# A change to a kernel

A Trainium2 kernel in raw Bass. Each change is traced through the code before it is run; then its result is given, and at the end why.

## The inputs

From the reference program:

~~~python
kernel_name = 'mk_vit_tower_cls_d1_tok_img768_r4_82b0e2'
~~~

The reference program's inputs, by name, type and shape:

~~~text
x: float32 [16, 3, 96, 96]
cls_tok: float32 [1, 1, 192]
L0_tok_ln_gamma: float32 [3840]
L0_tok_ln_beta: float32 [3840]
L0_tok_W: float32 [3840, 192]
L0_tok_b: float32 [192]
L0_attn_qkv_w: float32 [576, 192]
L0_attn_qkv_b: float32 [576]
L0_attn_proj_w: float32 [192, 192]
L0_attn_proj_b: float32 [192]
L0_ffn_in_weight: float32 [768, 192]
L0_ffn_in_bias: float32 [768]
L0_ffn_out_weight: float32 [768, 192]
~~~

## The kernel

This version passes the check below. Parts that the changes do not touch are left out, as marked.

~~~python
from contextlib import ExitStack
import concourse.bass as bass
from concourse import mybir
F32 = mybir.dt.float32
I32 = mybir.dt.int32
ALU = mybir.AluOpType
ACT = mybir.ActivationFunctionType
AX = mybir.AxisListType
NIMG, CH, IMG, PS = 16, 3, 96, 16
GR = IMG // PS
ROWS = NIMG * GR
N = GR * GR + 1
T = NIMG * N
HID, HALF = 192, 96
NH, D = 12, 16
NSH = 5
FEAT = PS * PS * CH * NSH
NCHUNK = 2 * CH + 2
FFN = 768
NF = FFN // 128
NT = -(-T // 128)
TILES = [(128 * i, min(128, T - 128 * i)) for i in range(NT)]
NPAIR = NIMG // 2
PP = 64 + N
G3 = 3 * N
VW = D + 1
TH = T // 2
EPS = 1e-5
NORM_EPS = 1e-12
ROOT_GUESS = 0x5f3759df
SCALE = float(D) ** -0.5
SIM_SCALE = 10.0
LAST_PAIR = [(t0 + n - 1) // (2 * N) for t0, n in TILES]
SIM0 = NPAIR + 2
Y_STEP = [p + 4 for p in LAST_PAIR]
YT_STEP = [s + 2 for s in Y_STEP]
Y2_STEP = [SIM0 + p + 4 for p in LAST_PAIR]
HT_STEP = [s + 1 if k < 3 else s + 2 for k, s in enumerate(Y2_STEP)]
STEPS = HT_STEP[-1] + 1
GROUPS = [(0, 3, 0), (3, 6, 1), (6, 10, 2), (10, NIMG, 4)]
MASK_STEP = [YT_STEP[k] + 1 for _, _, k in GROUPS]
UP_BANKS, DOWN_BANKS = (2, 5, 0), (1, 3, 4, 6, 7)
WI_STEP, WI_BANK = (9, 9, 11), (5, 2, 5)
UP_AT = {STEPS - 4: (0, 1), STEPS - 3: (2, 3), STEPS - 2: (4,), STEPS - 1: (5,)}
EARLY = NPAIR // 2
MASKED = [(half, hd) for hd in range(6) for half in range(2)]
KCH = [128] * (2 * CH) + [HALF, HALF]
LAST_TILE = [(2 * N * (p + 1) - 1) // 128 for p in range(NPAIR)]
def output_of(step, lag):
    m = step - lag
    if 0 <= m < NPAIR:
        return m
    if SIM0 <= m < SIM0 + NPAIR:
        return m - SIM0 + NPAIR
    return None
def vit(nc, x, cls_tok, gamma, beta, W, b_tok, qkv_w, qkv_b, proj_w, proj_b, in_w, in_b, out_w, out):
    with ExitStack() as ctx:
        def sb(name, shape):
            return ctx.enter_context(nc.sbuf_tensor(name, shape, F32))
        def sem(name):
            return ctx.enter_context(nc.semaphore(name))
        bank = [ctx.enter_context(nc.psum_tensor(f"bank{i}", [128, 512], F32)) for i in range(8)]
        X = sb("X", [ROWS, CH, PS * IMG])
        XTB = sb("XTB", [ROWS, 2, CH, IMG])
        XTBR = sb("XTBR", [ROWS, GR, 2 * CH, PS])
        XLR = sb("XLR", [ROWS, GR, 2, CH, PS])
        XTS = sb("XTS", [128, 2, NCHUNK, T])
        XT, XS = XTS[:, 0], XTS[:, 1]
        XR = XTS[0:ROWS, 1].rearrange("p k t -> p (k t)")[:, 0:2 * CH * GR * 128].rearrange(
            "p (k w f) -> p k w f", k=2 * CH, w=GR)
        WP = sb("WP", [128, NSH, 2, CH, HID])
        WH = sb("WH", [HALF, 2, HID])
        WE = sb("WE", [128, NCHUNK, HID + 1])
        GN = sb("GN", [128, 2, 2, NSH, CH])
        GP = sb("GP", [128, 2, 2, NSH, CH])
        GH = sb("GH", [HALF, 2, 2])
        ident = sb("ident", [128, 128])
        sh = [sb(f"sh{s}", [128, 128]) for s in range(4)]
        ZP = HALF - PS
        sel = sb("sel", [128, 6, ZP + PS + ZP])
        inv_n = sb("inv_n", [128, 1])
        R = sb("R", [4, HID])
        IND = sb("IND", [4, NIMG, N])
        neg0 = sb("neg0", [4, 128])
        g1n = sb("g1n", [128, HID])
        BASE = sb("BASE", [128, NT, HID])
# ... lines 87 to 99 left out
        hnT = sb("hnT", [HALF + 1, 2, T])
        m10 = sb("m10", [128, 1])
# ... lines 102 to 107 left out
        WQ = sb("WQ", [HALF + 1, 2, 3, HID])
        WO = sb("WO", [HALF + 1, 2, HID])
        WI = sb("WI", [HALF, 2, FFN])
        mask6 = sb("mask6", [HALF, 6])
        mask12 = sb("mask12", [G3, 4, 3])
        qT, kT = (X[:, :, :].rearrange("p c w -> p (c w)")[:, 2 * T * k:2 * T * (k + 1)]
                  .rearrange("p (h t) -> p h t", h=2) for k in range(2))
        K6 = XTS[0:HALF].rearrange("p a k t -> p (a k t)")[:, 0:2 * 6 * T].rearrange(
            "p (h q b j n) -> p h q b j n", h=2, q=2, j=3, n=N)
        VB = sb("VB", [G3, NIMG, 4 * 3, VW])
        mx = sb("mx", [PP, 2, NH])
        Pr = sb("Pr", [PP, 2, NH, N])
        PT = sb("PT", [G3, 2, 4, PP])
        ro = sb("ro", [PP, 2, NH])
        On = sb("On", [PP, 2, HID])
        OT = sb("OT", [HALF + 1, 2, T])
        ysq = sb("ysq", [128, 2, HID])
        ss = sb("ss", [128, NT, NH])
        rn = sb("rn", [128, NT, NH])
        Y = sb("Y", [128, NT, HID])
        YT = sb("YT", [HALF, 2, T])
        E1 = sb("E1", [G3, 2, 4, 2 * N])
        E2 = sb("E2", [G3, 2, 4, 2 * N])
        h2 = sb("h2", [128, NT, HID])
        bn2 = sb("bn2", [128, NT, 6])
        mv2 = sb("mv2", [128, NT, 2])
        rstd2 = sb("rstd2", [128, NT])
        hn2 = sb("hn2", [128, NT, HID])
        hn2T = sb("hn2T", [HALF, 2, T])
        hn3 = WP[0:HALF + 1].rearrange("p s e c n -> p (s e c n)")[:, 0:2 * 3 * T].rearrange(
            "p (k b j n) -> p k b j n", k=2, j=3, n=N)
        hT = WP[:, :, :, :, :].rearrange("p s e c n -> p (s e c n)")[:, 0:NF * T].rearrange("p (f t) -> p f t", f=NF)
        res = sb("res", [128, NT, HID])
        S = {}
        for name in (
            "gb_in x0_in x1_in x2_in xtb_in w0_in w1_in w2_in w3_in w4_in wh_in gh_sb rows_in qkv_in proj_in "
            "ffnw_in bias_in out_done "
            "pool_step consts_ready wzero masks_ready ones_rows xlr_ready xtb_ready xr_v xr_a xcls_zero vones_ready "
            "dve_step act_step "
            "placed_mm placed cnt_done xt_mm xt_evac_v xt_evac_a xs_a weff weff_a xs_sum sq_mm gp_own sums_mm "
            "sums_sb g1_mm g1_sb base_mm base_sb wt_mm wt_a "
            "emb_mm nvar_ready std_ready h1_ready mv_ready std1_ready rn_ready mv2_ready rstd2_ready hn_ready hnt_mm hnt_sb hn3_early hn3_late q_mm k_mm q_sb k_sb "
            "k6_v k6_a v_mm v_sb "
            "s_mm p_sub p_exp pt_mm pt_sb pv_mm on_ready ot_mm ot_sb "
            "y_mm ysq_ready ss_ready y_ready yt_mm yt_sb t6_v t6_a wo_sb wi_sb ysb_ready "
            "s2_mm e1_ready e2_ready "
            "y2_mm h2_ready hn2_ready hn2t_mm hn2t_sb up_mm gelu_done down_mm res_ready"
        ).split():
            S[name] = sem(name)
# ... lines 157 to 162 left out
        def halo_rows(v, k, side):
            if k == 0:
                return v[:, 0 if side == 0 else PS - 1, 1 + side].rearrange("r c n -> c r n")
            return v[0 if side == 0 else PS - 1, :, 3 + side].rearrange("q c n -> c q n")
        def head_rows(half, hd, b0, b1):
            return K6[:, half, hd // 3, b0:b1, hd % 3, :]
        def tokens(buf, half, b0, b1):
            return buf[:, half, N * b0:N * b1].rearrange("p (b n) -> p b n", n=N)
        def reorder(c, e):
            return (XR[:, 2 * c + e].rearrange("p w (r h) -> p w r h", h=8),
                    X[:, c, :].rearrange("p (r w h e) -> p e w r h", w=GR, h=8, e=2)[:, e])
        block = ctx.enter_context(nc.Block())
        @block.sync
        def _(sp):
# ... lines 177 to 220 left out
            for i, (t0, n) in enumerate(TILES):
                sp.wait_ge(S["res_ready"], i + 1)
                sp.dma_start(out_v[t0:t0 + n, :], res[0:n, i, :]).then_inc(S["out_done"], 16)
            sp.wait_ge(S["out_done"], 16 * NT)
        @block.gpsimd
        def _(pool):
            g = nc.gpsimd
            steps = [0]
            def link(ins):
                steps[0] += 1
                ins.then_inc(S["pool_step"], 1)
                pool.wait_ge(S["pool_step"], steps[0])
# ... lines 233 to 236 left out
            steps[0] = 6
            pool.wait_ge(S["pool_step"], 6)
            def diagonal(m, base, lo, hi):
                v = m[:, :].rearrange("p (a h) -> p a h", h=8)[:, :, lo:hi]
                return g.affine_select(out=v, in_=v, compare_op=ALU.not_equal, fill=1.0, base=-base - lo,
                                       pattern=[[-8, 16], [-1, hi - lo]], channel_multiplier=1)
# ... lines 243 to 255 left out
            g.memset(eps[:, :], EPS).then_inc(S["consts_ready"], 1)
            g.memset(m10[:, :], -SIM_SCALE).then_inc(S["consts_ready"], 1)
            g.memset(XT[:, :, :].rearrange("p k (b n) -> p k b n", n=N)[:, :, :, 0], 0.0).then_inc(S["xcls_zero"], 1)
            for c in range(CH):
                pool.wait_ge(S[f"x{c}_in"], 16)
                Xc = X[:, c, :].rearrange("p (r w) -> p w r", w=IMG)
                g.tensor_copy(XLR[:, 1:GR, 0, c, :], Xc[:, PS - 1:IMG - 1:PS, :]).then_inc(S["xlr_ready"], 1)
# ... lines 263 to 285 left out
            for n, (k, into, rows) in enumerate(((2, 0, 128), (3, 1, 128), (4, 0, 128), (5, 1, 128), (7, 6, HALF))):
                pool.wait_ge(S["xs_a"], k + 1)
                if n in (2, 3):
                    pool.wait_ge(S["xs_sum"], n - 1)
                g.tensor_tensor(XS[0:rows, into, :], XS[0:rows, into, :], XS[0:rows, k, :], ALU.add)\
                 .then_inc(S["xs_sum"], 1)
            for b in range(NIMG):
                ins = g.tensor_copy(VB[:, b, :, D], mask12[:, :, :].rearrange("p g j -> p (g j)"))
            ins.then_inc(S["vones_ready"], 1)
            pool.wait_ge(S["vones_ready"], 1)
            g.memset(hnT[HALF:HALF + 1, :, :], 1.0).then_inc(S["ones_rows"], 1)
            g.memset(OT[HALF:HALF + 1, 1, :], 1.0).then_inc(S["ones_rows"], 1)
            def inv_root(dst, src, n, width, op, floor, done):
                x, y, t = (root[0:n, q, 0:width] for q in range(3))
                link(g.tensor_scalar(x, src, floor, None, op))
                link(g.tensor_scalar(y.bitcast(I32), x.bitcast(I32), -0.5, ROOT_GUESS, ALU.mult, ALU.add))
                for k in range(3):
                    link(g.tensor_tensor(t, y, y, ALU.mult))
                    link(g.tensor_tensor(t, t, x, ALU.mult))
                    link(g.tensor_scalar(t, t, -0.5, 1.5, ALU.mult, ALU.add))
                    if k < 2:
                        link(g.tensor_tensor(y, t, y, ALU.mult))
                g.tensor_tensor(dst, t, y, ALU.mult).then_inc(done, 1)
            for k, (t0, n) in enumerate(TILES):
                pool.wait_ge(S["ss_ready"], k + 1)
                if k:
                    pool.wait_ge(S["rn_ready"], k)
                inv_root(rn[0:n, k], ss[0:n, k], n, NH, ALU.max, NORM_EPS * NORM_EPS, S["rn_ready"])
            for k, (t0, n) in enumerate(TILES):
                pool.wait_ge(S["mv2_ready"], k + 1)
                pool.wait_ge(*((S["rstd2_ready"], k) if k else (S["rn_ready"], NT)))
                inv_root(rstd2[0:n, k:k + 1], mv2[0:n, k, 1:2], n, 1, ALU.add, EPS, S["rstd2_ready"])
        @block.scalar
        def _(act):
            a = nc.scalar
            def evac_xt(k, hf):
                src = bank[2 * (k % 2) + hf][0:KCH[k], 0:3 * ROWS].rearrange("p (w h b) -> p w h b", w=3, h=GR)
                dst = XT[0:KCH[k], k, :].rearrange("p (b n) -> p n b", n=N)[:, 1:N, :]\
                    .rearrange("p (h w) b -> p w h b", w=GR)[:, 3 * hf:3 * hf + 3]
                return dst, src
# ... lines 326 to 351 left out
            act.wait_ge(S["base_mm"], 1)
            a.activation(g1n[:, :], bank[7][:, 0:HID], ACT.Copy).then_inc(S["g1_sb"], 1)
            nl = TILES[-1][1]
            a.activation(BASE[0:nl, NT - 1, :], bank[7][0:nl, HID:2 * HID], ACT.Copy).then_inc(S["base_sb"], 1)
            for q in range(2):
                act.wait_ge(S["base_mm"], q + 2)
                a.activation(BASE[:, 2 * q:2 * q + 2, :],
                             bank[6 - q][:, 0:HID * 2].rearrange("p (i n) -> p i n", i=2), ACT.Copy)\
                 .then_inc(S["base_sb"], 1)
            def std_of(dst, src, scale, done):
                a.activation(dst, src, ACT.Sqrt, bias=eps[0:dst.shape[0], :], scale=scale).then_inc(done, 1)
            act.wait_ge(S["consts_ready"], 14)
            for i in range(NT + 1):
# ... lines 365 to 386 left out
            def mask_rows(buf, half, hd, images, done):
                a.activation(head_rows(half, hd, *images), tokens(buf, half, *images), ACT.Copy, scale=mask6[:, hd:hd + 1])\
                 .then_inc(done, 1)
            def from_transposed(dst, i, src):
                t0, n = TILES[i]
                return a.activation(dst[:, :, t0:t0 + n],
                                    src[0:HALF, 0:256].rearrange("p (k t) -> p k t", k=2)[:, :, 0:n], ACT.Copy)
            for i in range(NT):
                act.wait_ge(S["hnt_mm"], i + 1)
                from_transposed(hnT[0:HALF], i, bank[i % 2]).then_inc(S["hnt_sb"], 1)
                if i == 2 or i == NT - 1:
                    th = 0 if i == 2 else 1
                    for half in range(2):
                        act.wait_ge(S["q_mm"], 2 * th + half + 1)
                        a.activation(qT[:, half, TH * th:TH * (th + 1)], bank[(5, 6, 3, 4)[2 * th + half]][0:HALF, 0:TH],
                                     ACT.Copy).then_inc(S["q_sb"], 1)
                    if th == 0:
                        act.wait_ge(S["masks_ready"], 3)
                        act.wait_ge(S["k_sb"], 2)
                        for half, hd in MASKED[8:]:
                            mask_rows(kT, half, hd, (0, NIMG // 2), S["k6_a"])
            def gelu(q):
                th, f = divmod(q, NF)
                act.wait_ge(S["up_mm"], q + 1)
                a.activation(hT[:, f, TH * th:TH * (th + 1)], bank[UP_BANKS[q % 3]][:, 0:TH], ACT.Gelu,
                             bias=inb[:, f:f + 1]).then_inc(S["gelu_done"], 1)
            WIf = WI[:, :, :].rearrange("p k f -> p (k f)")
            for i in range(STEPS):
                if 1 <= i <= NPAIR:
                    p = i - 1
                    act.wait_ge(S["pt_mm"], p + 1)
                    if p >= 2:
                        act.wait_ge(S["pv_mm"], p - 1)
                    a.activation(PT[:, p % 2], bank[2][0:G3, 0:4 * PP].rearrange("p (g t) -> p g t", g=4),
                                 ACT.Copy).then_inc(S["pt_sb"], 1)
                if i < NPAIR:
                    act.wait_ge(S["p_sub"], i + 1)
                    a.activation(Pr[:, i % 2], Pr[:, i % 2], ACT.Exp, scale=SCALE).then_inc(S["p_exp"], 1)
                if i < EARLY:
                    act.wait_ge(S["k_sb"], 4)
                    mask_rows(kT, *MASKED[8 + i], (NIMG // 2, NIMG), S["k6_a"])
                    if i < 3:
# ... lines 429 to 431 left out
                if SIM0 <= i < SIM0 + NPAIR:
                    p = i - SIM0
                    act.wait_ge(S["consts_ready"], 14)
                    act.wait_ge(S["s2_mm"], p + 1)
                    if p >= 2:
                        act.wait_ge(S["e2_ready"], p - 1)
                    a.activation(E1[:, p % 2], bank[p % 2][0:G3, 0:8 * N].rearrange("p (g t) -> p g t", g=4),
                                 ACT.Exp, bias=m10[0:G3, :], scale=SIM_SCALE).then_inc(S["e1_ready"], 1)
                for g, (b0, b1, k) in enumerate(GROUPS):
                    if i == MASK_STEP[g]:
                        act.wait_ge(S["yt_sb"], k + 1)
                        act.wait_ge(S["s_mm"], -(-b1 // 2))
                        for half, hd in MASKED[8:]:
                            mask_rows(YT, half, hd, (b0, b1), S["t6_a"])
                m = output_of(i, 3)
                if m is not None:
                    act.wait_ge(S["ot_mm"], m + 1)
                    p = m % NPAIR
                    if m >= NPAIR:
                        act.wait_ge(S["y_mm"], LAST_TILE[p] + 1)
                    a.activation(OT[0:HALF, :, 2 * N * p:2 * N * (p + 1)].rearrange("p k (b n) -> p k b n", n=N),
                                 bank[4][0:HALF, 0:256].rearrange("p (k b n) -> p k b n", k=2, b=2)[:, :, :, 0:N],
                                 ACT.Copy).then_inc(S["ot_sb"], 1)
                if i == 4:
                    act.wait_ge(S["wt_mm"], 3)
                    a.activation(inb[:, :], bank[7][:, 2 * HID:2 * HID + NF], ACT.Copy).then_inc(S["wo_sb"], 1)
                    a.activation(WO[0:HALF, :, :], bank[7][0:HALF, 0:2 * HID].rearrange("p (k n) -> p k n", k=2),
                                 ACT.Copy).then_inc(S["wo_sb"], 1)
                for k, (t0, n) in enumerate(TILES):
                    if i == YT_STEP[k]:
                        act.wait_ge(S["yt_mm"], k + 1)
                        from_transposed(YT, k, bank[7]).then_inc(S["yt_sb"], 1)
                    if i == HT_STEP[k]:
                        act.wait_ge(S["hn2t_mm"], k + 1)
                        from_transposed(hn2T, k, bank[7]).then_inc(S["hn2t_sb"], 1)
                for k, (t0, n) in enumerate(TILES):
                    if i == Y_STEP[k]:
                        act.wait_ge(S["y_mm"], k + 1)
                        a.activation(Y[0:n, k], bank[6][0:n, 0:HID], ACT.Copy).then_inc(S["ysb_ready"], 1)
                        if k >= 2:
                            act.wait_ge(S["ss_ready"], k - 1)
                        a.activation(ysq[0:n, k % 2], bank[6][0:n, 0:HID], ACT.Square).then_inc(S["ysq_ready"], 1)
                for q in range(3):
                    if i == WI_STEP[q] + 1:
                        act.wait_ge(S["wt_mm"], 4 + q)
                        a.activation(WIf[:, 512 * q:512 * (q + 1)], bank[WI_BANK[q]][0:HALF, :], ACT.Copy)\
                         .then_inc(S["wi_sb"], 1)
                for q in UP_AT.get(i, ()):
                    gelu(q)
# ... lines 481 to 483 left out
        def _(dve):
            v = nc.vector
            steps = [0]
            def link(ins):
                steps[0] += 1
                ins.then_inc(S["dve_step"], 1)
                dve.wait_ge(S["dve_step"], steps[0])
# ... lines 491 to 496 left out
            for c in range(CH):
                dve.wait_ge(S[f"x{c}_in"], 16)
                dst, src = reorder(c, 0)
                v.tensor_copy(dst, src).then_inc(S["xr_v"], 1)
            dve.wait_ge(S["gp_own"], 1)
            dve.wait_ge(S["placed_mm"], 2)
# ... lines 503 to 547 left out
            for i in range(NT + 2):
# ... lines 549 to 558 left out
                if 1 <= i <= NT:
# ... lines 560 to 568 left out
                    v.scalar_tensor_tensor(out=h1[0:n, k], in0=u[0:n, k % 2], scalar=rstd[0:n, k:k + 1],
                                           in1=BASE[0:n, k], op0=ALU.mult, op1=ALU.add).then_inc(S["h1_ready"], 1)
                    dve.wait_ge(S["h1_ready"], k + 1)
                    link(v.bn_stats(bn[0:n, k], h1[0:n, k]))
                    v.bn_aggr(mv[0:n, k], bn[0:n, k]).then_inc(S["mv_ready"], 1)
                if i >= 2:
# ... lines 575 to 578 left out
                    v.tensor_scalar(hn[0:n, k], h1[0:n, k], mv[0:n, k, 0:1], rstd1[0:n, k:k + 1],
                                    ALU.subtract, ALU.mult).then_inc(S["hn_ready"], 1)
            def mask_rows(buf, half, hd, images, done):
                v.tensor_scalar(head_rows(half, hd, *images), tokens(buf, half, *images), mask6[:, hd:hd + 1], None, ALU.mult)\
                 .then_inc(done, 1)
            for th in range(2):
                for half in range(2):
                    dve.wait_ge(S["k_mm"], 2 * th + half + 1)
                    v.tensor_copy(kT[:, half, TH * th:TH * (th + 1)], bank[(7, 2, 6, 7)[2 * th + half]][0:HALF, 0:TH])\
                     .then_inc(S["k_sb"], 1)
                if th == 0:
                    dve.wait_ge(S["masks_ready"], 3)
                    dve.wait_ge(S["k_sb"], 2)
                    for half, hd in MASKED[:8]:
                        mask_rows(kT, half, hd, (0, NIMG // 2), S["k6_v"])
            dve.wait_ge(S["hnt_sb"], NT)
            dve.wait_ge(S["ones_rows"], 2)
            for j in range(3):
                v.tensor_copy(hn3[:, :, 0:NIMG // 2, j, :], hnT[:, :, 0:TH].rearrange("p k (b n) -> p k b n", n=N))\
                 .then_inc(S["hn3_early"], 1)
            for i in range(STEPS):
                if i < NPAIR:
# ... lines 601 to 607 left out
                    dve.wait_ge(S["vones_ready"], 1)
                    dve.wait_ge(S["v_mm"], i + 1)
                    for bb in range(2):
                        ins = v.tensor_tensor(
# ... lines 612 to 614 left out
                            ALU.mult)
                    ins.then_inc(S["v_sb"], 1)
                if i < EARLY:
                    dve.wait_ge(S["k_sb"], 4)
                    for half, hd in MASKED[2 * i:2 * i + 2]:
                        mask_rows(kT, half, hd, (NIMG // 2, NIMG), S["k6_v"])
                if SIM0 <= i < SIM0 + NPAIR:
                    p = i - SIM0
                    dve.wait_ge(S["e1_ready"], p + 1)
                    if p >= 2:
                        dve.wait_ge(S["pv_mm"], NPAIR + p - 1)
                    v.scalar_tensor_tensor(out=E2[:, p % 2].rearrange("p g t -> p (g t)"),
                                           in0=bank[p % 2][0:G3, 0:8 * N], scalar=0.0,
                                           in1=E1[:, p % 2].rearrange("p g t -> p (g t)"),
                                           op0=ALU.is_ge, op1=ALU.mult).then_inc(S["e2_ready"], 1)
                for k, (t0, n) in enumerate(TILES):
                    if i == HT_STEP[k]:
                        dve.wait_ge(S["rstd2_ready"], k + 1)
                        v.tensor_scalar(hn2[0:n, k], h2[0:n, k], mv2[0:n, k, 0:1], rstd2[0:n, k:k + 1],
                                        ALU.subtract, ALU.mult).then_inc(S["hn2_ready"], 1)
                    if i == YT_STEP[k]:
                        dve.wait_ge(S["rn_ready"], k + 1)
# ... lines 637 to 644 left out
                            mask_rows(YT, half, hd, (b0, b1), S["t6_v"])
                m = output_of(i, 2)
                if m is not None:
                    dve.wait_ge(S["pv_mm"], m + 1)
                    if m >= 2:
                        dve.wait_ge(S["ot_mm"], m - 1)
                    o = bank[3][0:PP, 0:NH * VW].rearrange("p (h d) -> p h d", d=VW)
                    link(v.reciprocal(ro[:, m % 2], o[:, :, D]))
                    v.tensor_tensor(On[:, m % 2].rearrange("p (h d) -> p h d", d=D), o[:, :, 0:D],
                                    ro[:, m % 2].unsqueeze(2).to_broadcast([PP, NH, D]), ALU.mult)\
                     .then_inc(S["on_ready"], 1)
                for k, (t0, n) in enumerate(TILES):
                    if i == Y_STEP[k]:
                        dve.wait_ge(S["ysb_ready"], k + 1)
                        dve.wait_ge(S["ysq_ready"], k + 1)
                        v.tensor_reduce(ss[0:n, k], ysq[0:n, k % 2].rearrange("p (h d) -> p h d", d=D), AX.X, ALU.add)\
                         .then_inc(S["ss_ready"], 1)
# ... lines 662 to 667 left out
            for i, (t0, n) in enumerate(TILES):
                dve.wait_ge(S["down_mm"], i + 1)
                v.tensor_tensor(res[0:n, i], bank[DOWN_BANKS[i]][0:n, 0:HID], h2[0:n, i], ALU.add).then_inc(S["res_ready"], 1)
        @block.tensor
        def _(pe):
# ... lines 673 to 687 left out
            for k in range(NCHUNK):
                if k < 2 * CH:
                    pe.wait_ge(S["xr_a" if k % 2 else "xr_v"], k // 2 + 1)
                elif k == 2 * CH:
                    pe.wait_ge(S["xlr_ready"], 4 * CH)
# ... lines 693 to 730 left out
            def emb(i, ks):
                t0, n = TILES[i]
                for k in ks:
                    ins = t.matmul(bank[i][0:n, 0:HID + 1], XT[0:KCH[k], k, t0:t0 + n], WE[0:KCH[k], k, :],
                                   start=k == 0, stop=k == NCHUNK - 1)
                return ins
# ... lines 737 to 747 left out
            def base(i, dst, c0):
                t0, n = TILES[i]
                return t.matmul(dst[0:n, c0:c0 + HID], IND[:, :, :].rearrange("p b n -> p (b n)")[:, t0:t0 + n], R[:, :],
                                start=True, stop=True)
# ... lines 752 to 759 left out
            for i, (t0, n) in enumerate(TILES):
                for k in (0, 1, 6):
                    t.matmul(bank[i][0:n, HID + 1:HID + 2], XS[0:KCH[k], k, t0:t0 + n], WE[0:KCH[k], k, HID:HID + 1],
                             start=k == 0, stop=k == 6).then_inc(S["sq_mm"], 1)
            for i in range(2, NT):
                if i == NT - 1:
# ... lines 766 to 777 left out
                emb(i, (0, 2, 4, 1, 3, 5, 6, 7)).then_inc(S["emb_mm"], 1)
            def to_features(src, i, dst):
                n = TILES[i][1]
                for kh in range(2):
                    ins = t.transpose(dst[0:HALF, 128 * kh:128 * kh + n], src[0:n, i, HALF * kh:HALF * (kh + 1)],
                                      ident[0:n, 0:n])
                return ins
            def queries_keys(th):
                for qk, done in ((1, S["k_mm"]), (0, S["q_mm"])):
                    for half in range(2):
                        dst = bank[((5, 6, 3, 4), (7, 2, 6, 7))[qk][2 * th + half]][0:HALF, 0:TH]
                        for kh in range(2):
                            K = HALF + kh
                            ins = t.matmul(dst, WQ[0:K, kh, qk, HALF * half:HALF * (half + 1)],
                                           hnT[0:K, kh, TH * th:TH * (th + 1)], start=kh == 0, stop=kh == 1)
                        ins.then_inc(done, 1)
            def to_feature_rows(i):
                pe.wait_ge(S["hn_ready"], i + 1)
                if i >= 2:
                    pe.wait_ge(S["hnt_sb"], i - 1)
                to_features(hn, i, bank[i % 2]).then_inc(S["hnt_mm"], 1)
            for i in range(3):
                to_feature_rows(i)
            pe.wait_ge(S["ones_rows"], 2)
            pe.wait_ge(S["bias_in"], 16 * 7)
            pe.wait_ge(S["wt_a"], 6)
# ... lines 804 to 807 left out
            pe.wait_ge(S["hnt_sb"], NT)
            pe.wait_ge(S["k_sb"], 1)
            pe.wait_ge(S["q_sb"], 2)
            queries_keys(1)
            def value_rows(p):
                pe.wait_ge(*((S["hn3_early"], 3) if p < EARLY else (S["hn3_late"], 3)))
                if p >= 1:
                    pe.wait_ge(S["v_sb"], p)
                for bb in range(2):
                    b = 2 * p + bb
                    for kh in range(2):
                        K = HALF + kh
                        ins = t.matmul(bank[5][0:G3, HID * bb:HID * (bb + 1)],
                                       hn3[0:K, kh, b].rearrange("p j n -> p (j n)"),
                                       WQ[0:K, kh, 2, :], start=kh == 0, stop=kh == 1)
                return ins
            def rows_of(bb):
                return 64 if bb == 0 else N
            def scores(p):
                for half in range(2):
                    for bb in range(2):
                        b, M = 2 * p + bb, rows_of(bb)
                        ins = t.matmul(bank[p % 2][64 * bb:64 * bb + M, 6 * N * half:6 * N * (half + 1)],
                                       qT[:, half, N * b:N * b + M],
                                       K6[:, half, :, b].rearrange("p q j n -> p q (j n)"),
                                       start=True, stop=True)
                return ins
            def values(p, weights, dst):
                for g in range(4):
                    for bb in range(2):
                        o = dst[64 * bb:64 * bb + rows_of(bb), 0:NH * VW].rearrange(
                            "p (h j q d) -> p h q j d", h=2, j=3, q=2)[:, g // 2, g % 2]
                        ins = t.matmul(o, weights(g, bb),
                                       VB[:, 2 * p + bb, 3 * g:3 * g + 3, :].rearrange("p j d -> p (j d)"),
                                       start=True, stop=True)
                return ins
            def out_features(p, dst):
                for kh in range(2):
                    ins = t.transpose(dst[0:HALF, 128 * kh:128 * kh + PP], On[:, p % 2, HALF * kh:HALF * (kh + 1)],
                                      ident[0:PP, 0:PP])
                return ins
            def project(i):
                t0, n = TILES[i]
                for kh in range(2):
                    K = HALF + kh
                    ins = t.matmul(bank[6][0:n, 0:HID], OT[0:K, kh, t0:t0 + n], WO[0:K, kh, :],
                                   start=kh == 0, stop=kh == 1)
                return ins
            def up(q):
                th, f = divmod(q, NF)
                pe.wait_ge(S["wi_sb"], 3)
                pe.wait_ge(S["hn2t_sb"], 3 if th == 0 else NT)
                if q >= 3:
                    pe.wait_ge(S["gelu_done"], q - 2)
                elif q == 2:
                    pe.wait_ge(S["e2_ready"], NPAIR)
                for kh in range(2):
                    ins = t.matmul(bank[UP_BANKS[q % 3]][:, 0:TH], WI[:, kh, 128 * f:128 * (f + 1)],
                                   hn2T[:, kh, TH * th:TH * (th + 1)], start=kh == 0, stop=kh == 1)
                ins.then_inc(S["up_mm"], 1)
            pe.wait_ge(S["k6_v"], 8)
            pe.wait_ge(S["k6_a"], 4)
            pe.wait_ge(S["q_sb"], 4)
            for i in range(STEPS):
                if i < NPAIR:
                    if i >= 2:
                        pe.wait_ge(S["p_sub"], i - 1)
                    if i == EARLY:
                        pe.wait_ge(S["k6_v"], 16)
                        pe.wait_ge(S["k6_a"], 8)
                    scores(i).then_inc(S["s_mm"], 1)
                    value_rows(i).then_inc(S["v_mm"], 1)
                if i == 3:
                    pe.wait_ge(S["proj_in"], 16)
                    pe.wait_ge(S["k_sb"], 4)
                    for kh in range(2):
                        for o in range(2):
# ... lines 885 to 889 left out
                if 1 <= i <= NPAIR:
                    p = i - 1
                    pe.wait_ge(S["p_exp"], p + 1)
                    if p >= 1:
                        pe.wait_ge(S["pt_sb"], p)
                    else:
                        pe.wait_ge(S["k_sb"], 2)
                    for g in range(4):
                        ins = t.transpose(bank[2][0:G3, PP * g:PP * (g + 1)],
# ... lines 899 to 901 left out
                if SIM0 <= i < SIM0 + NPAIR:
                    p = i - SIM0
                    groups = sum(b0 < 2 * p + 2 for b0, _, _ in GROUPS)
                    pe.wait_ge(S["t6_v"], 8 * groups)
                    pe.wait_ge(S["t6_a"], 4 * groups)
                    if p >= 2:
                        pe.wait_ge(S["e2_ready"], p - 1)
                    for g in range(4):
                        half, par = divmod(g, 2)
                        for bb in range(2):
                            cols = slice(N * (2 * p + bb), N * (2 * p + bb + 1))
                            ins = t.matmul(bank[p % 2][0:G3, N * (2 * g + bb):N * (2 * g + bb + 1)],
                                           K6[:, half, par, 2 * p + bb].rearrange("p j n -> p (j n)"), YT[:, half, cols],
                                           start=True, stop=True)
                    ins.then_inc(S["s2_mm"], 1)
                m = output_of(i, 2)
                if m is not None:
                    if m < NPAIR:
                        pe.wait_ge(S["pt_sb"], m + 1)
                        pe.wait_ge(S["v_sb"], m + 1)
                    else:
                        pe.wait_ge(S["e2_ready"], m - NPAIR + 1)
                    if m >= 1:
                        pe.wait_ge(S["on_ready"], m)
                    p = m % NPAIR
                    values(p, (lambda g, bb: PT[:, p % 2, g, 64 * bb:64 * bb + rows_of(bb)]) if m < NPAIR else
                           (lambda g, bb: E2[:, p % 2, g, N * bb:N * bb + rows_of(bb)]), bank[3])\
                        .then_inc(S["pv_mm"], 1)
                m = output_of(i, 3)
                if m is not None:
                    pe.wait_ge(S["on_ready"], m + 1)
                    if m >= 1:
                        pe.wait_ge(S["ot_sb"], m)
                    out_features(m, bank[4]).then_inc(S["ot_mm"], 1)
                for k in range(NT):
# ... lines 937 to 941 left out
                    if i == HT_STEP[k]:
                        pe.wait_ge(S["hn2_ready"], k + 1)
                        pe.wait_ge(*((S["hn2t_sb"], k) if k else (S["yt_sb"], NT)))
                        to_features(hn2, k, bank[7]).then_inc(S["hn2t_mm"], 1)
                for k in range(NT):
                    if i == Y_STEP[k]:
                        pe.wait_ge(S["wo_sb"], 2)
                        pe.wait_ge(S["ot_sb"], LAST_PAIR[k] + 1)
                        if k >= 1:
                            pe.wait_ge(S["ysq_ready"], k)
                        project(k).then_inc(S["y_mm"], 1)
                    if i == Y2_STEP[k]:
                        pe.wait_ge(S["ot_sb"], NPAIR + LAST_PAIR[k] + 1)
                        pe.wait_ge(*((S["h2_ready"], k) if k else (S["ysq_ready"], NT)))
                        project(k).then_inc(S["y2_mm"], 1)
                for c in range(3):
                    if i == WI_STEP[c]:
                        pe.wait_ge(S["ffnw_in"], 32)
                        if c == 0:
                            pe.wait_ge(S["v_sb"], NPAIR)
                        elif c == 1:
                            pe.wait_ge(S["pt_sb"], NPAIR)
                        else:
                            pe.wait_ge(S["wi_sb"], 1)
                        for q in range(4 * c, 4 * c + 4):
                            kh, f = divmod(q, NF)
                            ins = t.transpose(bank[WI_BANK[c]][0:HALF, 128 * (q % 4):128 * (q % 4 + 1)],
                                              inw[:, f, HALF * kh:HALF * (kh + 1)], ident[:, :])
                        ins.then_inc(S["wt_mm"], 1)
                for q in UP_AT.get(i, ()):
# ... lines 972 to 974 left out
            for i, (t0, n) in enumerate(TILES):
                pe.wait_ge(S["gelu_done"], NF if t0 + n <= TH else 2 * NF)
                for f in range(NF):
                    ins = t.matmul(bank[DOWN_BANKS[i]][0:n, 0:HID], hT[:, f, t0:t0 + n], w2[:, f, :],
                                   start=f == 0, stop=f == NF - 1)
                ins.then_inc(S["down_mm"], 1)
_INS = ["x", "cls_tok", "L0_tok_ln_gamma", "L0_tok_ln_beta", "L0_tok_W", "L0_tok_b", "L0_attn_qkv_w",
        "L0_attn_qkv_b", "L0_attn_proj_w", "L0_attn_proj_b", "L0_ffn_in_weight", "L0_ffn_in_bias",
        "L0_ffn_out_weight"]
def kernel(**inputs):
# ... lines 985 to 990 left out
    for name in _INS:
        a = _np.ascontiguousarray(inputs[name])
        arrays[f"in_{name}"] = a
        args.append(nc.dram_tensor(f"in_{name}", a.shape, _mybir.dt.from_np(a.dtype), kind="ExternalInput").ap())
    args.append(nc.dram_tensor("out_0", (NIMG, N, HID), F32, kind="ExternalOutput").ap())
# ... lines 996 to 999 left out
~~~

## The check

Each version is built for the chip and then run in the instruction-level simulator with its race detector on. The run must end, and the outputs must be finite and agree with the reference within bounds. A version can fail by a data race, a semaphore race, a deadlock, NaN or inf, wrong values, a read of memory that it has not written, or a refusal by the build. The simulator fills memory that was never written with NaN and refuses most reads of bytes that still belong to an earlier tile. The race detector takes semaphore waits and drains, with what follows from them, as order. Queue order serves between TensorE's matmuls and transposes, except in the row-tile case below; on another engine it does not order a compute instruction's write after an earlier compute instruction's read, whatever the distance. It also counts as data races, when nothing orders them, two engines on one PSUM bank and 32-partition quadrant, reads included; two matmuls from different row tiles of one tiling mode into one bank and quadrant; and two Pool instructions in which different Q7 cores both read or both write the same 16 partitions, the cores being counted from each operand's start partition. A wait on an engine's compute instruction covers its earlier compute instructions. Most reads of SBUF or PSUM bytes last written under another tensor's name are refused, padding included.

## Change 1, to the kernel above

~~~diff
--- before.py
+++ after.py
@@ -40,8 +40,9 @@
 GROUPS = [(0, 3, 0), (3, 6, 1), (6, 10, 2), (10, NIMG, 4)]
 MASK_STEP = [YT_STEP[k] + 1 for _, _, k in GROUPS]
 UP_BANKS, DOWN_BANKS = (2, 5, 0), (1, 3, 4, 6, 7)
-WI_STEP, WI_BANK = (9, 9, 11), (5, 2, 5)
+WI_STEP, WI_BANK = (9, 10, 10), (2, 5, 2)
 UP_AT = {STEPS - 4: (0, 1), STEPS - 3: (2, 3), STEPS - 2: (4,), STEPS - 1: (5,)}
+V2_AT = {1: [(0, 1, 6)], 2: [(1, 2, 6)], 3: [(2, 3, 6)], 4: [(3, 4, 6)], 8: [(4, 6, 5)], 9: [(6, 8, 5)]}
 EARLY = NPAIR // 2
 MASKED = [(half, hd) for hd in range(6) for half in range(2)]
 KCH = [128] * (2 * CH) + [HALF, HALF]
@@ -114,6 +115,8 @@
                   .rearrange("p (h t) -> p h t", h=2) for k in range(2))
         K6 = XTS[0:HALF].rearrange("p a k t -> p (a k t)")[:, 0:2 * 6 * T].rearrange(
             "p (h q b j n) -> p h q b j n", h=2, q=2, j=3, n=N)
+        V2 = XTS[0:PP].rearrange("p a k t -> p (a k t)")[:, 2 * 6 * T:2 * 6 * T + NPAIR * NH * VW].rearrange(
+            "p (i h d) -> p i h d", i=NPAIR, h=NH)
         VB = sb("VB", [G3, NIMG, 4 * 3, VW])
         mx = sb("mx", [PP, 2, NH])
         Pr = sb("Pr", [PP, 2, NH, N])
@@ -126,8 +129,8 @@
         rn = sb("rn", [128, NT, NH])
         Y = sb("Y", [128, NT, HID])
         YT = sb("YT", [HALF, 2, T])
-        E1 = sb("E1", [G3, 2, 4, 2 * N])
-        E2 = sb("E2", [G3, 2, 4, 2 * N])
+        E1 = sb("E1", [PP, 2, NH * N])
+        E2 = sb("E2", [PP, 2, NH * N])
         h2 = sb("h2", [128, NT, HID])
         bn2 = sb("bn2", [128, NT, 6])
         mv2 = sb("mv2", [128, NT, 2])
@@ -137,7 +140,7 @@
         hn3 = WP[0:HALF + 1].rearrange("p s e c n -> p (s e c n)")[:, 0:2 * 3 * T].rearrange(
             "p (k b j n) -> p k b j n", k=2, j=3, n=N)
         hT = WP[:, :, :, :, :].rearrange("p s e c n -> p (s e c n)")[:, 0:NF * T].rearrange("p (f t) -> p f t", f=NF)
-        res = sb("res", [128, NT, HID])
+        res = Y
         S = {}
         for name in (
             "gb_in x0_in x1_in x2_in xtb_in w0_in w1_in w2_in w3_in w4_in wh_in gh_sb rows_in qkv_in proj_in "
@@ -147,7 +150,7 @@
             "placed_mm placed cnt_done xt_mm xt_evac_v xt_evac_a xs_a weff weff_a xs_sum sq_mm gp_own sums_mm "
             "sums_sb g1_mm g1_sb base_mm base_sb wt_mm wt_a "
             "emb_mm nvar_ready std_ready h1_ready mv_ready std1_ready rn_ready mv2_ready rstd2_ready hn_ready hnt_mm hnt_sb hn3_early hn3_late q_mm k_mm q_sb k_sb "
-            "k6_v k6_a v_mm v_sb "
+            "k6_v k6_a v_mm v_sb v2_mm v2_sb v2_ones "
             "s_mm p_sub p_exp pt_mm pt_sb pv_mm on_ready ot_mm ot_sb "
             "y_mm ysq_ready ss_ready y_ready yt_mm yt_sb t6_v t6_a wo_sb wi_sb ysb_ready "
             "s2_mm e1_ready e2_ready "
@@ -306,6 +309,10 @@
                     if k < 2:
                         link(g.tensor_tensor(y, t, y, ALU.mult))
                 g.tensor_tensor(dst, t, y, ALU.mult).then_inc(done, 1)
+            pool.wait_ge(S["sq_mm"], 3 * NT)
+            pool.wait_ge(S["ones_rows"], 2)
+            g.memset(V2[:, :, :, D], 1.0).then_inc(S["v2_ones"], 1)
+            pool.wait_ge(S["v2_ones"], 1)
             for k, (t0, n) in enumerate(TILES):
                 pool.wait_ge(S["ss_ready"], k + 1)
                 if k:
@@ -435,14 +442,20 @@
                     act.wait_ge(S["s2_mm"], p + 1)
                     if p >= 2:
                         act.wait_ge(S["e2_ready"], p - 1)
-                    a.activation(E1[:, p % 2], bank[p % 2][0:G3, 0:8 * N].rearrange("p (g t) -> p g t", g=4),
-                                 ACT.Exp, bias=m10[0:G3, :], scale=SIM_SCALE).then_inc(S["e1_ready"], 1)
+                    a.activation(E1[:, p % 2], bank[p % 2][0:PP, 0:NH * N], ACT.Exp, bias=m10[0:PP, :],
+                                 scale=SIM_SCALE).then_inc(S["e1_ready"], 1)
                 for g, (b0, b1, k) in enumerate(GROUPS):
                     if i == MASK_STEP[g]:
                         act.wait_ge(S["yt_sb"], k + 1)
                         act.wait_ge(S["s_mm"], -(-b1 // 2))
                         for half, hd in MASKED[8:]:
                             mask_rows(YT, half, hd, (b0, b1), S["t6_a"])
+                for v0, v1, b in V2_AT.get(i, ()):
+                    act.wait_ge(S["v2_mm"], v1)
+                    for p in range(v0, v1):
+                        a.activation(V2[:, p, :, 0:D],
+                                     bank[b][0:PP, HID * (p - v0):HID * (p - v0 + 1)].rearrange("p (h d) -> p h d", d=D),
+                                     ACT.Copy).then_inc(S["v2_sb"], 1)
                 m = output_of(i, 3)
                 if m is not None:
                     act.wait_ge(S["ot_mm"], m + 1)
@@ -623,10 +636,8 @@
                     dve.wait_ge(S["e1_ready"], p + 1)
                     if p >= 2:
                         dve.wait_ge(S["pv_mm"], NPAIR + p - 1)
-                    v.scalar_tensor_tensor(out=E2[:, p % 2].rearrange("p g t -> p (g t)"),
-                                           in0=bank[p % 2][0:G3, 0:8 * N], scalar=0.0,
-                                           in1=E1[:, p % 2].rearrange("p g t -> p (g t)"),
-                                           op0=ALU.is_ge, op1=ALU.mult).then_inc(S["e2_ready"], 1)
+                    v.scalar_tensor_tensor(out=E2[:, p % 2], in0=bank[p % 2][0:PP, 0:NH * N], scalar=0.0,
+                                           in1=E1[:, p % 2], op0=ALU.is_ge, op1=ALU.mult).then_inc(S["e2_ready"], 1)
                 for k, (t0, n) in enumerate(TILES):
                     if i == HT_STEP[k]:
                         dve.wait_ge(S["rstd2_ready"], k + 1)
@@ -648,11 +659,17 @@
                     dve.wait_ge(S["pv_mm"], m + 1)
                     if m >= 2:
                         dve.wait_ge(S["ot_mm"], m - 1)
-                    o = bank[3][0:PP, 0:NH * VW].rearrange("p (h d) -> p h d", d=VW)
-                    link(v.reciprocal(ro[:, m % 2], o[:, :, D]))
-                    v.tensor_tensor(On[:, m % 2].rearrange("p (h d) -> p h d", d=D), o[:, :, 0:D],
-                                    ro[:, m % 2].unsqueeze(2).to_broadcast([PP, NH, D]), ALU.mult)\
-                     .then_inc(S["on_ready"], 1)
+                    parts = [(3, 0, PP)] if m < NPAIR else [(3, 0, N), (2, 64, PP)]
+                    for b, p0, p1 in parts:
+                        o = bank[b][p0:p1, 0:NH * VW].rearrange("p (h d) -> p h d", d=VW)
+                        ins = v.reciprocal(ro[p0:p1, m % 2], o[:, :, D])
+                        if b == parts[-1][0]:
+                            link(ins)
+                    for b, p0, p1 in parts:
+                        o = bank[b][p0:p1, 0:NH * VW].rearrange("p (h d) -> p h d", d=VW)
+                        ins = v.tensor_tensor(On[p0:p1, m % 2].rearrange("p (h d) -> p h d", d=D), o[:, :, 0:D],
+                                              ro[p0:p1, m % 2].unsqueeze(2).to_broadcast([p1 - p0, NH, D]), ALU.mult)
+                    ins.then_inc(S["on_ready"], 1)
                 for k, (t0, n) in enumerate(TILES):
                     if i == Y_STEP[k]:
                         dve.wait_ge(S["ysb_ready"], k + 1)
@@ -832,14 +849,23 @@
                                        K6[:, half, :, b].rearrange("p q j n -> p q (j n)"),
                                        start=True, stop=True)
                 return ins
-            def values(p, weights, dst):
+            def values(p):
                 for g in range(4):
                     for bb in range(2):
-                        o = dst[64 * bb:64 * bb + rows_of(bb), 0:NH * VW].rearrange(
+                        o = bank[3][64 * bb:64 * bb + rows_of(bb), 0:NH * VW].rearrange(
                             "p (h j q d) -> p h q j d", h=2, j=3, q=2)[:, g // 2, g % 2]
-                        ins = t.matmul(o, weights(g, bb),
+                        ins = t.matmul(o, PT[:, p % 2, g, 64 * bb:64 * bb + rows_of(bb)],
                                        VB[:, 2 * p + bb, 3 * g:3 * g + 3, :].rearrange("p j d -> p (j d)"),
                                        start=True, stop=True)
+                return ins
+            def values2(p):
+                for k in range(NH):
+                    half, q, j = k // 6, k // 3 % 2, k % 3
+                    c0 = VW * (6 * half + 2 * j + q)
+                    for bb in range(2):
+                        a0, a1 = 64 * bb, 64 * bb + N
+                        ins = t.matmul(bank[3 - bb][a0:a1, c0:c0 + VW], E2[a0:a1, p % 2, N * k:N * (k + 1)],
+                                       V2[a0:a1, p, k, :], start=True, stop=True)
                 return ins
             def out_features(p, dst):
                 for kh in range(2):
@@ -859,8 +885,8 @@
                 pe.wait_ge(S["hn2t_sb"], 3 if th == 0 else NT)
                 if q >= 3:
                     pe.wait_ge(S["gelu_done"], q - 2)
-                elif q == 2:
-                    pe.wait_ge(S["e2_ready"], NPAIR)
+                elif q == 0:
+                    pe.wait_ge(S["on_ready"], 2 * NPAIR)
                 for kh in range(2):
                     ins = t.matmul(bank[UP_BANKS[q % 3]][:, 0:TH], WI[:, kh, 128 * f:128 * (f + 1)],
                                    hn2T[:, kh, TH * th:TH * (th + 1)], start=kh == 0, stop=kh == 1)
@@ -906,14 +932,28 @@
                     pe.wait_ge(S["t6_a"], 4 * groups)
                     if p >= 2:
                         pe.wait_ge(S["e2_ready"], p - 1)
-                    for g in range(4):
-                        half, par = divmod(g, 2)
+                    for half in range(2):
                         for bb in range(2):
-                            cols = slice(N * (2 * p + bb), N * (2 * p + bb + 1))
-                            ins = t.matmul(bank[p % 2][0:G3, N * (2 * g + bb):N * (2 * g + bb + 1)],
-                                           K6[:, half, par, 2 * p + bb].rearrange("p j n -> p (j n)"), YT[:, half, cols],
-                                           start=True, stop=True)
+                            b = 2 * p + bb
+                            ins = t.matmul(bank[p % 2][64 * bb:64 * bb + N, 6 * N * half:6 * N * (half + 1)],
+                                           YT[:, half, N * b:N * (b + 1)],
+                                           K6[:, half, :, b].rearrange("p q j n -> p q (j n)"), start=True, stop=True)
                     ins.then_inc(S["s2_mm"], 1)
+                for v0, v1, b in V2_AT.get(i, ()):
+                    if i == 1:
+                        pe.wait_ge(S["k_sb"], 4)
+                        pe.wait_ge(S["v2_ones"], 1)
+                    elif i == 8:
+                        pe.wait_ge(S["v_sb"], NPAIR)
+                    else:
+                        pe.wait_ge(S["v2_sb"], v0)
+                    for p in range(v0, v1):
+                        for kh in range(2):
+                            for bb in range(2):
+                                K, M, t0 = HALF + kh, rows_of(bb), N * (2 * p + bb)
+                                ins = t.matmul(bank[b][64 * bb:64 * bb + M, HID * (p - v0):HID * (p - v0 + 1)],
+                                               hnT[0:K, kh, t0:t0 + M], WQ[0:K, kh, 2, :], start=kh == 0, stop=kh == 1)
+                        ins.then_inc(S["v2_mm"], 1)
                 m = output_of(i, 2)
                 if m is not None:
                     if m < NPAIR:
@@ -921,12 +961,12 @@
                         pe.wait_ge(S["v_sb"], m + 1)
                     else:
                         pe.wait_ge(S["e2_ready"], m - NPAIR + 1)
+                        pe.wait_ge(S["v2_sb"], NPAIR)
+                        pe.wait_ge(S["wi_sb"], 3)
                     if m >= 1:
                         pe.wait_ge(S["on_ready"], m)
                     p = m % NPAIR
-                    values(p, (lambda g, bb: PT[:, p % 2, g, 64 * bb:64 * bb + rows_of(bb)]) if m < NPAIR else
-                           (lambda g, bb: E2[:, p % 2, g, N * bb:N * bb + rows_of(bb)]), bank[3])\
-                        .then_inc(S["pv_mm"], 1)
+                    (values if m < NPAIR else values2)(p).then_inc(S["pv_mm"], 1)
                 m = output_of(i, 3)
                 if m is not None:
                     pe.wait_ge(S["on_ready"], m + 1)
@@ -947,8 +987,7 @@
                     if i == Y_STEP[k]:
                         pe.wait_ge(S["wo_sb"], 2)
                         pe.wait_ge(S["ot_sb"], LAST_PAIR[k] + 1)
-                        if k >= 1:
-                            pe.wait_ge(S["ysq_ready"], k)
+                        pe.wait_ge(*((S["ysq_ready"], k) if k else (S["v2_sb"], EARLY)))
                         project(k).then_inc(S["y_mm"], 1)
                     if i == Y2_STEP[k]:
                         pe.wait_ge(S["ot_sb"], NPAIR + LAST_PAIR[k] + 1)
@@ -957,12 +996,7 @@
                 for c in range(3):
                     if i == WI_STEP[c]:
                         pe.wait_ge(S["ffnw_in"], 32)
-                        if c == 0:
-                            pe.wait_ge(S["v_sb"], NPAIR)
-                        elif c == 1:
-                            pe.wait_ge(S["pt_sb"], NPAIR)
-                        else:
-                            pe.wait_ge(S["wi_sb"], 1)
+                        pe.wait_ge(*((S["pt_sb"], NPAIR), (S["v2_sb"], NPAIR), (S["wi_sb"], 1))[c])
                         for q in range(4 * c, 4 * c + 4):
                             kh, f = divmod(q, NF)
                             ins = t.transpose(bank[WI_BANK[c]][0:HALF, 128 * (q % 4):128 * (q % 4 + 1)],
~~~

### Trace

1. Hunks, in order.
 - `WI_STEP, WI_BANK` become (9, 10, 10) and (2, 5, 2); `V2_AT` is new.
 - `V2` is a view of XTS, partitions 0:101, flat 7104 to 8736.
 - E1/E2 become [101, 2, 444]; `res = Y`; semaphores v2_mm, v2_sb, v2_ones are new.
 - Pool: memset of `V2[:, :, :, D]` after `sq_mm` and `ones_rows`.
 - ACT: E1 reads `bank[p % 2][0:PP, 0:444]`; V2 copies from banks 6 and 5.
 - DVE: E2 in the new layout; the output stage reads banks 3 and 2 for m >= 8.
 - PE: `values` loses its parameters; `values2` is new; `up` waits on `on_ready`; s2 swaps its operands; V2 matmuls are added; `project(0)` and the WI waits change.

2. Constants. N=37, T=592, NPAIR=8, PP=101, SIM0=10, STEPS=24. Y_STEP is [5,7,9,10,11], HT_STEP is [16,18,20,22,23], MASK_STEP is [8,10,12,14].

3. Space. E1 and E2 each grow by (888-592)*4 = 1184 bytes per partition, and dropping `res` saves 5*192*4 = 3840. The total shrinks.

4. Does V2 overlay live data? XTS holds 2*8*592 = 9472 floats and K6 uses 0:7104. V2 lies in XS chunks 4, 5 and part of 6. Chunks 4 and 5 are read by the Pool sums, chunk 6 by the sq matmuls. Those matmuls add one to `sq_mm` each, three per tile over five tiles: 15. The wait `S["sq_mm"], 3 * NT` therefore covers chunk 6 directly and the sums through the values the matmuls consume (their own wait is left out). All these views carry the tensor name XTS, so no foreign-name read arises. Closed.

5. Pool neighbours. The two `ones_rows` memsets start at partition 96, the V2 memset at 0, so different cores meet the same partitions. `pool.wait_ge(S["ones_rows"], 2)` separates them, and `v2_ones` is awaited before `inv_root`. Nothing in this Pool prefix depends on the later step loop.

6. V2 production. At i=1 the PE waits `k_sb` 4, so the third K evacuation has freed bank 6, and `v2_ones`. Pair 0: bb=0 writes rows 0:64, bb=1 rows 64:101, columns 0:192. With kh outer, the start flags of the two bb fall in quadrants 0-1 and 2-3, so neither clears the other's open group. hnT reaches column 74*7+64 = 582 at most, within 592. At i=2,3,4 the wait is v2_sb 1, 2, 3; ACT evacuates each pair in the same step. `project(0)` at step 5 waits v2_sb 4 before reusing bank 6. At i=8 bank 5 takes pairs 4 and 5 in columns 0:384 after `v_sb` 8. The second pair's start clears bits, not the first pair's finished data. At i=9, v2_sb 6 guards the reuse.

7. WI. c=0 at step 9 uses bank 2 after `pt_sb` 8. c=1 at step 10 uses bank 5 after v2_sb 8, delivered by ACT at step 9. c=2 at step 10 reuses bank 2 after wi_sb 1.
 Does c=2 wait in a circle? ACT delivers wi_sb 1 at the end of its step 10. Before that ACT needs s2_mm 1, ot_mm 8 and y_mm 4, all issued by PE in step 10 ahead of the WI loop. It also needs ss_ready 2, from DVE step 7. No circle. ACT takes c=1 and c=2 at step 11 on wt_mm 5 and 6.

8. Similarity scores. Output rows are 64*bb to +37, columns 222*half to +222, total 444 of 512. E1 reads rows 0:101, so who wrote rows 37:63? The attention `scores` of pairs 6 and 7 wrote banks 1 and 0 with M=64 over the same columns. A start flag clears bits and keeps data, as the Trainium skill's PSUM page states, so those rows hold old raw scores. exp(10*s-10) would overflow there only for s above about 9.9; the inputs' scale is not printed. Those rows of E2 are never used: `values2` reads 0:37 and 64:101. This is a residual risk, not a finding.
 Overwriting banks 0 and 1 for p=0,1 is ordered after the DVE score reads, because `t6_v` increments follow them on DVE. For p>=2, e2_ready covers it.

9. Orientation. E2 rows are tokens t, columns are keys n. `values2` computes the sum over t of E2[t, n]*V2[t]. The similarity of normalised Y with itself is symmetric, and the row sum comes from the ones column. The numbers agree with the old form.

10. Head order. K6 gives column block k = 6*half+3*q+j, matching `half, q, j = k // 6, k // 3 % 2, k % 3`. `values` places block 3g+j, the same k, at position 6*half+2*j+q, and `c0` equals that times 17. Is V2 block k the same head as VB block k? Both come from `WQ[..., 2, :]`; the VB copy's operands are partly left out. One tensor_tensor per image covers all twelve heads, and its 3-D patterns would not hold the four free dims of a permuted read, so a straight copy is indicated. V2 then agrees.

11. `values2` banks. bb=0 contracts partitions 0:37 into bank 3 rows 0:37; bb=1 contracts 64:101 into bank 2 rows 64:101. The two row tiles never share a bank. The first trip, m=8 at step 12, waits wi_sb 3 (ACT step 11), v2_sb 8 and on_ready 8, so bank 2 is evacuated. m=15 falls at step 19. `pv_mm` sits on the last matmul; the skill's TensorE page says matmuls complete in program order, so bank 3's writes are covered too.

12. DVE output. For m>=8 the first reciprocal has no increment, and the second is linked; a wait on it covers the earlier one. Each tensor_tensor has one PSUM input, starting at partition 0 or 64 like its SBUF input. On rows 37:63 keep finite values from m=6 and 7, and OT reads only 0:37 and 64:101. Reuse of ro and On is ordered through pv_mm and ot_mm.

13. `up`. q=0 at step 20 waits on_ready 16 (DVE step 19), freeing bank 2. Bank 5 is free by wi_sb 3. Bank 0 for q=2 follows e2_ready 8, already awaited by PE at step 19. The removed wait is subsumed. Bank 3 for `down` follows on_ready 16 as well.

14. `res = Y`. Shapes agree. DVE writes Y only after `down_mm`, which follows every PE read of Y and, through it, the normalisation. The output DMA waits `res_ready`.

15. Weighing. No unordered access or cycle appears. The riskiest new access is bank 2 rows 64:101 in `values2`, closed by `pe.wait_ge(S["wi_sb"], 3)` and `on_ready`. What remains is the unseen VB copy and the old scores going through Exp. The forecast is a pass.

Verdict before the run: it passes the check (chance of passing: 82 in 100).

### Result

The version produced NaN or inf.

~~~text
NonfiniteError: dt.float32@bank0_set:[[512, 101], [1, 444]]_acted has 7 nonfinite elements, 0.01560966907501561%
~~~

## Trying a fix

Step 8 named this risk. The message's `bank0` pattern, 101 rows by 444 columns, is the `E1` activation's read for even `p`. Its 7 nonfinite results fit old scores in rows 37:63, which the M=37 similarity matmuls leave. They must be overwritten by bounded values.

~~~diff
--- before.py
+++ after.py
@@ -936,6 +936,6 @@
                         for bb in range(2):
                             b = 2 * p + bb
-                            ins = t.matmul(bank[p % 2][64 * bb:64 * bb + N, 6 * N * half:6 * N * (half + 1)],
-                                           YT[:, half, N * b:N * (b + 1)],
+                            ins = t.matmul(bank[p % 2][64 * bb:64 * bb + rows_of(bb), 6 * N * half:6 * N * (half + 1)],
+                                           YT[:, half, N * b:N * b + rows_of(bb)],
                                            K6[:, half, :, b].rearrange("p q j n -> p q (j n)"), start=True, stop=True)
                     ins.then_inc(S["s2_mm"], 1)
~~~

Rows 37:63 now receive products with the pair's second image, whose normalised tokens keep the Exp argument near or below zero. The existing mask waits already cover that image, the largest column is 582 of 592, and quadrants and matmul counts stay the same. `values2` still skips those rows. The remaining risk is a fault in the new output stage or in the unseen VB head order, which the early stop may have hidden. Chance of passing: 88 in 100.

The patched version passed the check.

The run confirms that the similarity Exp now gives finite results and that the later steps pass too; nothing ran on a chip. The patch cures the stale read with real products, adds no wait and gives up no part of the change. Since `values2` never reads those rows, it changes no output value either. Two numbers were off: "rows 37:63" should be the slice 37:64, and "the largest column is 582 of 592" holds for `bb` = 0 only, since `bb` = 1 of pair 7 reads up to 592.

## Why change 1 failed

The deciding rule comes from the check: the Exp's result may hold no NaN or inf, whether or not it is used. Before change 1, the read was `0:G3`, and stationary operands of 111 columns wrote all those rows and all 296 columns, so nothing stale was read. `values2` reads `E2` rows 0:37 and 64:101 alone, so the infinities reach no output: only the checker objects. A chip run was not made.

The trace in hindsight. Step 8 reached the place and dismissed it: "This is a residual risk, not a finding." It gave weight to the rows being unused by `values2`, although the check names NaN or inf as a failure. The input scale is not printed, but the leftovers are raw query-key products. Attention puts them through the step behind `p_sub`, whose lines are left out, and its own Exp scales by `SCALE`; here the raw values are multiplied by 10, with a bias of only -10. Nothing printed bounds them at step 8's threshold, so this read deserved first rank.

Two slips in step 8: "pairs 6 and 7 wrote banks 1 and 0" is reversed, as `p % 2` gives pair 6 bank 0 and pair 7 bank 1; and the gap as a slice is 37:64, 27 rows, not 37:63. Step 12 repeats the second slip for `On`. Step 6 errs too, without effect: `hnT` is read up to column 592, by `bb` = 1 of pair 7, not up to "582 at most". Step 15 carried the old scores only as a leftover doubt and forecast a pass. The other risk it named, the unseen VB copy, did no harm: the patched version passed with V2's head order as it was.

To carry over. When a change makes one instruction read across a partition gap that its producer no longer writes, find the last data left in the gap and put it through the function's scale and bias. An Exp overflow there fails a check on finite values even if the rows are never used.
